# A change to a kernel

A Trainium2 kernel in raw Bass. Each change is traced through the code before it is run; then its result is given, and at the end why.

## The inputs

The reference program's inputs, by name, type and shape:

~~~text
x: float32 [16, 128, 512]
ctx_1024: float32 [16, 2048, 512]
L0_xattn_wq: float32 [512, 512]
L0_xattn_bq: float32 [512]
L0_xattn_wk: float32 [512, 512]
L0_xattn_bk: float32 [512]
L0_xattn_wv: float32 [512, 512]
L0_xattn_bv: float32 [512]
L0_xattn_wo: float32 [512, 512]
L0_xattn_bo: float32 [512]
L0_attn_in_proj_w: float32 [2048, 512]
L0_attn_conv_w: float32 [1024, 4]
L0_attn_conv_b: float32 [1024]
L0_attn_x_proj_w: float32 [64, 1024]
L0_attn_dt_proj_w: float32 [1024, 32]
L0_attn_dt_proj_b: float32 [1024]
L0_attn_A_log: float32 [1024, 16]
L0_attn_D: float32 [1024]
L0_attn_out_proj_w: float32 [512, 1024]
L0_attn_mlp_w1: float32 [2048, 512]
L0_attn_mlp_b1: float32 [2048]
L0_attn_mlp_w2: float32 [512, 2048]
L0_attn_mlp_b2: float32 [512]
L0_attn_norm1_w: float32 [512]
L0_ffn_cond: float32 [4, 2048, 256]
L0_ffn_mask: float32 [4, 2048]
L0_ffn_W_shared: float32 [512, 512]
L0_ffn_W_expert: float32 [512, 512]
L0_ffn_W_gate: float32 [512, 7]
L0_ffn_bias: float32 [512]
~~~

## The kernel

This version passes the check below. Parts that the changes do not touch are left out, as marked.

~~~python
from contextlib import ExitStack
import numpy as np
import concourse.bass as bass
from concourse import mybir
F32 = mybir.dt.float32
F32R = mybir.dt.float32r
ALU = mybir.AluOpType
ACT = mybir.ActivationFunctionType
AX = mybir.AxisListType
P = 128
LN_EPS = 1e-5
RMS_EPS = 1e-6
class Chain:
    def __init__(self, eng, sem):
        self.eng, self.sem, self.base, self.n = eng, sem, 0, 0
# ... lines 16 to 24 left out
def cross_attention(nc, x, wq_t, bq, ctx_t, wk_t, wv_t, bk, bv, bo, q_dram, attn_dram, x_dram, heads, semaphores):
# ... lines 26 to 47 left out
    with ExitStack() as ctx:
        def sb(name, shape, dt=F32):
            return ctx.enter_context(nc.sbuf_tensor(name, shape, dt))
        def sem(name):
            return semaphores.enter_context(nc.semaphore(name))
# ... lines 53 to 118 left out
        def block_cols(s):
            return slice(s * block_keys, (s + 1) * block_keys)
        def head_rows(j):
            return slice(j * hd, (j + 1) * hd)
# ... lines 123 to 186 left out
        def run_gpsimd(pool):
# ... lines 188 to 195 left out
            def low_part(n, slot):
                pool.wait_ge(c_hi_ready, n + 1)
                pool.tensor_tensor(c_lo[:, slot], c_raw[:], c_hi[:, slot].bitcast(F32),
                                   ALU.subtract).then_inc(c_lo_ready, 1)
# ... lines 200 to 222 left out
        def run_scalar(act):
            act.sem_inc(v_ready, chunks)
            def high_queries(i):
                for b in range(group):
                    act.wait_ge(turned, i * group + b + 1)
                    act.copy(xn_hi[i % 2][:, :, b * P:(b + 1) * P],
# ... lines 229 to 244 left out
            def batch(i):
                for s in range(blocks):
# ... lines 247 to 251 left out
                    for r in range(per_block):
# ... lines 253 to 257 left out
                        act.copy(v_sb[:, s * per_block + r, :], value_bank(s, r)).then_inc(v_ready, 1)
                for t in range(tiles):
# ... lines 260 to 266 left out
                    if t == 0:
                        act.wait_ge(proj_ready, (i + 1) * blocks * 2 * chunks)
                        act.copy(v_sb[:, tiles - 1, :], value_bank(blocks - 1, per_block - 1)).then_inc(v_ready, 1)
            with act.Fori(0, batches) as i:
                batch(i)
        def run_vector(dve):
# ... lines 273 to 277 left out
            def split_weights(n, loaded, hi, lo):
                dve.wait_ge(loaded, 16)
                raw = v_sb[:, n * chunks:(n + 1) * chunks, :]
                dve.tensor_copy(hi[:], raw).then_inc(weights_high, 1)
                dve.wait_ge(weights_high, n + 1)
                dve.tensor_tensor(lo[:], raw, hi[:].bitcast(F32), ALU.subtract).then_inc(weights_split, 1)
# ... lines 284 to 286 left out
            def normalise(i):
# ... lines 288 to 299 left out
                for b in range(group):
                    ins = dve.tensor_scalar(xn[:, b, :], x_sb[i][:, b, :], moments[:, b, 0:1],
                                            rstd[:, b:b + 1], ALU.subtract, ALU.mult)
                ins.then_inc(xn_ready, 1)
            def low_queries(i):
                for b in range(group):
                    cols = slice(b * P, (b + 1) * P)
                    dve.wait_ge(xn_hi_ready, i * group + b + 1)
                    dve.tensor_tensor(xn_lo[i % 2][:, :, cols], turned_ps[:, b, :].rearrange("p (k t) -> p k t", t=P),
                                      xn_hi[i % 2][:, :, cols].bitcast(F32), ALU.subtract).then_inc(xn_lo_ready, 1)
# ... lines 310 to 314 left out
            dve.tensor_tensor(wq_lo, wq, wq_hi.bitcast(F32), ALU.subtract).then_inc(wq_split, 1)
# ... lines 316 to 324 left out
            def split_queries(i):
# ... lines 326 to 328 left out
                dve.tensor_tensor(q_lo[:], q_raw[:], q_hi[:].bitcast(F32), ALU.subtract).then_inc(q_split, 1)
            def low_keys(n, s, g):
                dve.wait_ge(k_hi_ready, n * chunks + g + 1)
                dve.scalar_tensor_tensor(k_lo[:, g, block_cols(s)], proj[:, g % 2, :], bk_sb[:, g:g + 1],
                                         k_hi[:, g, block_cols(s)].bitcast(F32), ALU.add, ALU.subtract
# ... lines 334 to 341 left out
            def divide(i, g):
                n = i * chunks + g
                qs = slice(g * queries, (g + 1) * queries)
# ... lines 345 to 401 left out
        def run_tensor(pe):
# ... lines 403 to 413 left out
            def project_queries(i, g):
                if i * chunks + g >= 2:
                    pe.wait_ge(q_ready, i * chunks + g - 1)
                cols = slice(g * P, (g + 1) * P)
# ... lines 418 to 448 left out
            def project_k(i, s, g, first):
# ... lines 450 to 459 left out
                gs = slice(g * P, (g + 1) * P)
# ... lines 461 to 464 left out
            def project_v(i, s, r, part=None):
# ... lines 466 to 474 left out
                rs = slice(r * P, (r + 1) * P)
# ... lines 476 to 495 left out
            def score_tile(i, t):
                ts = slice(t * P, (t + 1) * P)
# ... lines 498 to 582 left out
def mamba(nc, x, attn_dram, wo_t, w_in_t, conv_w, conv_b, w_x_t, w_dt_t, dt_b, a_log, d_skip,
# ... lines 584 to 592 left out
    T = group * seq
    pairs = inner_chunks // 2
    SG = 2
    groups = states // SG
    units = groups * pairs
    rows = rank + 2 * states
    half = inner_chunks // 2
    LAST_PAIR_AT = units - groups
    assert seq == P and inner_chunks == 2 * chunks == 8 and rows == 64 and pairs == 4 and taps == 4
    assert steps % 2 == 0 and rank % 32 == 0
    PE_HEADS, PE_OUT_LAST, PE_TURN, PE_IN_X, PE_X, PE_DT = (0, 2), 3, 6, (8, 9, 10, 12), 16, (18, 21)
    PE_IN_Z, PE_OUT = (13, 14, 15, 17, 22, 23, 25, 26), (27, 29, 31)
    POOL_DT_U1, POOL_DT_H1, POOL_DT_U2, POOL_DT_U3, POOL_RSTD, POOL_OUT = 0, 3, 6, 8, 5, 11
    POOL_LOW = (26, 31)
    POOL_DT_H0 = 30
# ... lines 608 to 614 stand in the diff
    POOL_C, POOL_C_LAST = (10, 11, 12, 17, 19), (9, 12, 26, 28)
    C_BEHIND = 2
    bc_dram = nc.dram_tensor("bc_scratch", (steps, 2 * states, T), F32).ap()
    with ExitStack() as ctx:
        def sb(name, shape, dt=F32):
            return ctx.enter_context(nc.sbuf_tensor(name, shape, dt))
        def psum(name, shape):
            return ctx.enter_context(nc.psum_tensor(name, shape, F32))
        def sem(name):
            return semaphores.enter_context(nc.semaphore(name))
        xn = sb("b_xn", [P, 2, group, width])
        conv_w_sb, conv_b_sb = sb("b_conv_w", [P, inner_chunks, taps]), sb("b_conv_b", [P, inner_chunks])
        a_neg, d_sb = sb("b_a", [P, inner_chunks, states]), sb("b_d", [P, inner_chunks])
        ident = sb("b_ident", [P, P])
        zeros = sb("b_zeros", [P, SG * 2 * group])
# ... lines 630 to 703 left out
        def wait_for_c_product(eng, i, m):
            if m in on_pool(i):
                eng.wait_ge(y_part_pool, i * len(POOL_C) + on_pool(i).index(m) + 1)
# ... lines 707 to 716 left out
        def run_sync(sp, store_last, wait_for_scores, load_first):
# ... lines 718 to 721 left out
            for half_k in range(2):
                wait_for_scores(half_k)
                ks = slice(half_k * chunks // 2, (half_k + 1) * chunks // 2)
                sp.dma_start(wo[:, ks], wo_v[:, ks]).then_inc(wo_loaded, 16)
# ... lines 726 to 796 left out
        def run_gpsimd(pool, in_last_step):
# ... lines 798 to 812 left out
            def norm_rstd(j):
# ... lines 814 to 818 left out
                pool.tensor_tensor(shift_ln[:], zeros[:, 0:group], shift_ln[:], ALU.subtract).then_inc(shift_ready, 1)
# ... lines 820 to 825 left out
            def rounding_error(j, h):
                pool.wait_ge(rounded, j * 2 + h + 1)
                pool.tensor_tensor(e_neg[h], e_neg[h], e_round[h], ALU.subtract).then_inc(low_ready, 1)
# ... lines 829 to 838 left out
            def make_dt_u(j, par, p):
                pool.wait_ge(dt_ready, j * 2 + p // 2 + 1)
                pool.wait_ge(u_ready, j + 1)
                pair = slice(2 * p, 2 * p + 2)
# ... lines 843 to 846 left out
            def body(i, par, first, last):
                j = i + 1
                for m in range(units):
# ... lines 850 to 871 left out
                    if not last:
                        if m == POOL_RSTD:
                            norm_rstd(j)
                        if m in POOL_LOW:
                            rounding_error(j, POOL_LOW.index(m))
# ... lines 877 to 883 left out
        def run_scalar(act, in_last_step, attention_done):
# ... lines 885 to 904 left out
            def take_turned(j):
                for b in range(group):
                    act.wait_ge(turned, j * group + b + 1)
                    act.copy(xn_t[:, :, b * P:(b + 1) * P],
# ... lines 909 to 916 left out
            def silu_u(j, par):
                for h in range(2):
                    act.wait_ge(x_taken, j * pairs + (h + 1) * (pairs // 2))
                    hc = slice(h * half, (h + 1) * half)
                    ins = act.activation(u[:, par, hc, :], u[:, par, hc, :], ACT.Silu)
                ins.then_inc(u_ready, 1)
            def take_z(j, par, n):
                act.wait_ge(z_product, j * pairs + n + 1)
                act.copy(gate[par][:, 2 * n:2 * n + 2, :],
# ... lines 926 to 929 left out
            def take_dbc(j, first):
# ... lines 931 to 933 left out
                act.copy(dt_low[0:rank, :], work[0:rank, 0, 0:T])
                act.copy(bc_rows[rank:rows, :], work[rank:rows, 0, 0:T]).then_inc(dbc_ready, 1)
# ... lines 936 to 944 left out
            def exp_of_abs(j, h):
                act.wait_ge(abs_ready, j * 2 + h + 1)
                act.activation(e_neg[h], e_neg[h], ACT.Exp, scale=-1.0).then_inc(exp_ready, 1)
            def round_sum(j, h):
                act.wait_ge(exp_ready, j * 2 + h + 1)
                act.activation(e_round[h], e_neg[h], ACT.Copy, bias=1.0).then_inc(one_added, 1)
                act.wait_ge(one_added, j * 2 + h + 1)
                act.activation(e_round[h], e_round[h], ACT.Copy, bias=-1.0).then_inc(rounded, 1)
# ... lines 953 to 960 left out
                ins.then_inc(y_begun, 1)
            def front(j, par):
                layernorm(j, par)
                take_turned(j)
                act.wait_ge(x_half_loaded, X_HALF_LOADED)
                for n in range(pairs):
                    tap(j, par, n)
                act.wait_ge(loaded, LOADED)
                act.activation(a_neg[:], a_neg[:], ACT.Exp).then_inc(a_ready, 1)
                silu_u(j, par)
                take_z(j, par, 0)
                take_dbc(j, True)
                take_t(j, par, 0)
                exp_of_abs(j, 0)
# ... lines 975 to 982 stand in the diff
                for m in range(units):
                    p, g = m // groups, m % groups
                    if m in Y_BEGIN:
                        if first and m == Y_BEGIN[0]:
                            attention_done(act)
                        begin_sums(i, par, p)
                    if not first or m >= 2:
                        k, n = (i, m - 2) if m >= 2 else (i - 1, units + m - 2)
                        if n in on_pool(k):
                            act.wait_ge(scanned, k * units + n + 1)
                        else:
                            wait_for_c_product(act, k, n)
                    if m % (units // 2) == 0:
                        act.wait_ge(dt_ready, i * 2 + p // 2 + 1)
                    slot = decay[:, m % 2].rearrange("p (q t) -> p q t", t=seq)
                    act.copy(slot[:, :, 0], zeros[:])
                    for s in range(SG):
                        for cc in range(2):
                            c, q = 2 * p + cc, (s * 2 + cc) * group
# ... lines 1002 to 1008 stand in the diff
                    if first:
                        if m in ACT_FIRST_Z:
                            take_z(i, par, 1 + ACT_FIRST_Z.index(m))
                    else:
                        if m == ACT_SQUARES:
                            take_squares(i - 1)
                        if m == ACT_SCALE:
                            scale_out(i - 1)
                    if last:
                        in_last_step(m)
                        continue
                    if m == ACT_XN:
                        layernorm(j, 1 - par)
                    if m == ACT_XN_T:
                        take_turned(j)
                    if m in ACT_TAP:
                        tap(j, 1 - par, ACT_TAP.index(m))
# ... lines 1026 to 1029 left out
                    if m in ACT_ABS:
                        take_t(j, 1 - par, ACT_ABS.index(m))
                    if m in ACT_EXP:
                        exp_of_abs(j, ACT_EXP.index(m))
                    if m in ACT_ROUND:
                        round_sum(j, ACT_ROUND.index(m))
                    if m == ACT_LOG0:
                        log(j, 0)
                    if m in ACT_Z:
                        take_z(j, 1 - par, ACT_Z.index(m))
# ... lines 1040 to 1042 left out
        def run_vector(dve, divide_last):
# ... lines 1044 to 1067 left out
            def rounding_error(j, h):
                dve.wait_ge(rounded, j * 2 + h + 1)
                dve.tensor_tensor(e_neg[h], e_neg[h], e_round[h], ALU.subtract).then_inc(low_ready, 1)
# ... lines 1071 to 1079 left out
            def end_pair(i, par, p):
                dve.wait_ge(summed, i * units + (p + 1) * groups + 4)
                dve.wait_ge(gate_ready, i + 1)
                pair = slice(2 * p, 2 * p + 2)
# ... lines 1084 to 1087 left out
                dve.wait_ge(xn_ready, t + 1)
                if not last:
                    dve.wait_ge(dt_ready, t * 2 + 4)
                for b in range(group):
                    dve.wait_ge(out_ready, t * group + b + 1)
                    dve.tensor_tensor(mix[:, b, :], work[:, b, :], xn[:, par, b, :], ALU.add).then_inc(sum_ready, 1)
            def front(j, par):
                chain.base, chain.n = 0, 0
                for b in range(group):
                    add_heads(j, b, 2 - b)
                divide_last()
                dve.wait_ge(x_half_loaded, X_HALF_LOADED)
                for n in range(pairs):
                    convolve(j, par, n)
                dve.wait_ge(a_ready, 1)
# ... lines 1103 to 1109 stand in the diff
                chain.base, chain.n = (i + 1) * FRONT_LINKS, 0
                for m in range(units):
                    p, g = m // groups, m % groups
                    dve.wait_ge(decay_ready, i * units + m + 1)
                    dve.wait_ge(drive_ready, i * units + m + 1)
                    increments = drive[:, m % 4].rearrange("p n c t -> p (n c t)")
                    state = increments if m in on_pool(i) else decay[:, m % 2]
                    dve.tensor_tensor_scan(state, decay[:, m % 2], increments,
                                           0.0, ALU.mult, ALU.add).then_inc(scanned, 1)
                    if g == 0:
                        if p > 0:
                            end_pair(i, par, p - 1)
                        elif not first:
                            end_pair(i - 1, 1 - par, pairs - 1)
                    if m not in on_pool(i):
                        dve.wait_ge(scanned, i * units + m + 1)
                        if p == 0:
                            dve.wait_ge(bc_loaded[g], i * 32 + 32)
                        dve.tensor_tensor(drive[:, m % 4],
                                          decay[:, m % 2].rearrange("p (n c t) -> p n c t", c=2, t=T),
                                          bc[:, g, 1].unsqueeze(2).to_broadcast([P, SG, 2, T]),
# ... lines 1131 to 1136 stand in the diff
                        add_heads(j, DVE_X1.index(m), 2)
                    if m in DVE_CONV:
                        convolve(j, 1 - par, DVE_CONV.index(m))
                if not last:
                    assert chain.n == FRONT_LINKS, chain.n
            run_steps(dve, front, body, lambda: end_pair(steps - 1, 1, pairs - 1))
            return lambda: add_input(steps - 1, 1, True)
        def run_tensor(pe, values_last):
            pe.sem_inc(summed, 4)
            pe.wait_ge(ready, 7)
            pe.wait_ge(wo_loaded, WO_LOADED)
            def project_heads(j, b, first):
                if b == 0:
                    pe.wait_ge(attn_loaded, j * 16 + 16)
                    if not first:
# ... lines 1152 to 1234 left out
            def body(i, par, first, last):
                j = i + 1
                for m in range(units):
# ... lines 1238 to 1247 left out
                    if not last:
                        if m in PE_HEADS:
                            project_heads(j, PE_HEADS.index(m), False)
                        if m == PE_TURN:
                            turn(j, 1 - par)
                        if m in PE_IN_X:
                            project_in_x(j, PE_IN_X.index(m))
                        if m == PE_X:
                            project_x(j, 1 - par)
                        if m in PE_DT:
                            project_dt(j, PE_DT.index(m))
                        if m in PE_IN_Z:
                            project_in_z(j, PE_IN_Z.index(m) // 2, PE_IN_Z.index(m) % 2)
                    if m in PE_OUT:
                        project_out(i, par, PE_OUT.index(m), last)
# ... lines 1263 to 1265 left out
            return lambda: project_out(steps - 1, 1, pairs - 1, True), sum_added
        return run_sync, run_gpsimd, run_scalar, run_vector, run_tensor
def feed_forward(nc, x1_dram, zm_dram, w1_t, b1, w2_t, b2, norm_w, w_gate, w_shared_t, w_expert_t, bias, out, semaphores):
    batches, _, width = x1_dram.shape
    hidden = w2_t.shape[0]
    gates = w_gate.shape[1]
    chunks, hidden_chunks = width // P, hidden // P
    group = 2
    steps = batches // group
    T = group * P
    LOWEST = -3.4e38
    LAG = 3
    GATES_READY = 3
    piece = 2
    pieces = hidden_chunks // piece
# ... lines 1281 to 1286 stand in the diff
        def sb(name, shape, dt=F32):
            return ctx.enter_context(nc.sbuf_tensor(name, shape, dt))
        def psum(name, shape):
            return ctx.enter_context(nc.psum_tensor(name, shape, F32))
        def sem(name):
            return semaphores.enter_context(nc.semaphore(name))
        mix = sb("c_mix", [P, group, width])
        b2_sb, norm_sb, bias_sb = sb("c_b2", [P, width]), sb("c_norm", [P, width]), sb("c_bias", [P, width])
        w_g, w_g_parts = sb("c_w_g", [P, chunks, gates]), sb("c_w_g_parts", [P, chunks, 2, 8], F32R)
        mean_sq = sb("c_mean_sq", [P, group])
        rms_rstd, rstd = sb("c_rms_rstd", [P, group]), sb("c_rstd", [P, group])
        stats, moments = sb("c_stats", [P, group, 6]), sb("c_moments", [P, group, 2])
        top = sb("c_top", [P, group, 8])
        neg_top, exps, exp_sum = sb("c_neg_top", [P, group]), sb("c_exps", [P, group, 8]), sb("c_exp_sum", [P, group])
        two, two_sum, token_weight = sb("c_two", [P, group, 2]), sb("c_two_sum", [P, group]), sb("c_tw", [P, group])
        wait_taker = sb("c_wait_taker", [P, 1])
        w1_hi = sb("c_w1_hi", [P, chunks, hidden], F32R)
        with nc.sbuf_tensor("c_w1_raw", [P, chunks, hidden], F32) as w1_raw:
# ... lines 1305 to 1309 left out
        logits, b1_sb = sb("c_logits", [P, group, 8]), sb("c_b1", [P, hidden_chunks])
        zm = sb("c_zm", [P, 2, group, width])
        zm_hi, zm_lo = sb("c_zm_hi", [P, chunks, T], F32R), sb("c_zm_lo", [P, chunks, T], F32R)
        w2_hi = sb("c_w2_hi", [P, hidden_chunks, width], F32R)
        with nc.sbuf_tensor("c_w2_raw", [P, hidden_chunks, width], F32) as w2_raw:
            pass
        w2_lo = sb("c_w2_lo", [P, hidden_chunks, width], F32R)
        w_s_hi = sb("c_w_s_hi", [P, chunks, width], F32R)
        with nc.sbuf_tensor("c_w_s_raw", [P, chunks, width], F32) as w_s_raw:
            pass
        w_s_lo = sb("c_w_s_lo", [P, chunks, width], F32R)
        w_e_hi = sb("c_w_e_hi", [P, chunks, width], F32R)
        with nc.sbuf_tensor("c_w_e_raw", [P, chunks, width], F32) as w_e_raw:
            pass
        w_e_lo = sb("c_w_e_lo", [P, chunks, width], F32R)
        with nc.sbuf_tensor("c_squares", [P, width], F32) as squares_raw:
            pass
        xf_hi, xf_lo = sb("c_xf_hi", [P, chunks, T], F32R), sb("c_xf_lo", [P, chunks, T], F32R)
        h_hi = sb("c_h_hi", [P, 4, T], F32R)
        with nc.sbuf_tensor("c_h", [P, 4, T], F32) as h:
            pass
        h_lo = sb("c_h_lo", [P, 4, T], F32R)
        xf = sb("c_xf", [P, group, width])
        out_sb = x1 = xf
        squares = squares_raw[:]
        acc = psum("c_acc", [P, group, 512])
        experts_ps = psum("c_experts_ps", [P, 2, 512])
        turned_ps = psum("c_turned_ps", [P, group, 512])
        ring = psum("c_ring", [P, 2, 512])
        ready = sem("c_ready")
        zm_loaded, x1_loaded = sem("c_zm_loaded"), sem("c_x1_loaded")
        w1_loaded = (sem("c_w1_even_loaded"), sem("c_w1_odd_loaded"))
        w2_loaded = (sem("c_w2_even_loaded"), sem("c_w2_odd_loaded"))
        consts_loaded, experts_loaded = sem("c_consts_loaded"), sem("c_experts_loaded")
        b1_loaded, w1_high = sem("c_b1_loaded"), sem("c_w1_high")
        w1_split, w2_high, w2_split = sem("c_w1_split"), sem("c_w2_high"), sem("c_w2_split")
        zm_turned, zm_hi_ready, zm_lo_ready = sem("c_zm_turned"), sem("c_zm_hi_ready"), sem("c_zm_lo_ready")
        h_product, h_ready = sem("c_h_product"), sem("c_h_ready")
        h_hi_ready, h_lo_ready = sem("c_h_hi_ready"), sem("c_h_lo_ready")
        h_used = sem("c_h_used")
        zm_biased = sem("c_zm_biased")
        mix_ready, squared, rms_ready = sem("c_mix_ready"), sem("c_squared"), sem("c_rms")
        x2_ready = sem("c_x2_ready")
        moments_ready, rstd_ready, xf_ready = sem("c_moments_ready"), sem("c_rstd_ready"), sem("c_xf_ready")
        xf_turned, xf_hi_ready, xf_lo_ready = sem("c_xf_turned"), sem("c_xf_hi_ready"), sem("c_xf_lo_ready")
        experts_high, experts_split = sem("c_experts_high"), sem("c_experts_split")
        gate_ready, gate_taken, w_g_split = sem("c_gate_ready"), sem("c_gate_taken"), sem("c_w_g_split")
        logits_ready, exp_ready = sem("c_logits_ready"), sem("c_exp_ready")
        ffn_ready, ffn_taken = sem("c_ffn_ready"), sem("c_ffn_taken")
        out_stored = sem("c_out_stored")
        dve_order = sem("c_dve_order")
        x1_v, zm_v, out_v = (t.rearrange("(s b) t d -> s t b d", b=group) for t in (x1_dram, zm_dram, out))
        def run_steps(eng, body):
            body(0, 0, True, False)
# ... lines 1364 to 1370 left out
        def piece_cols(n):
            return slice(n * piece * P, (n + 1) * piece * P)
        def piece_rows(n):
            return slice(n * piece, (n + 1) * piece)
        def load_w2(sp, n):
            sp.dma_start(w2_raw[:, piece_rows(n), :], w2_v[:, piece_rows(n), :]).then_inc(w2_loaded[n % 2], 16)
        def load_first(sp, wait_for_scan, wait_for_sum):
            for n in range(pieces):
# ... lines 1379 to 1387 left out
        def high_w1(act, m):
            if m in ACT_HIGH:
                n = ACT_HIGH.index(m)
                act.wait_ge(w1_loaded[n % 2], (n // 2 + 1) * 16)
                act.copy(w1_hi[:, :, piece_cols(n)], w1_raw[:, :, piece_cols(n)]).then_inc(w1_high, 1)
        def low_w1(pool, n):
            cols = piece_cols(n)
            pool.wait_ge(w1_high, n + 1)
            pool.tensor_tensor(w1_lo[:, :, cols], w1_raw[:, :, cols], w1_hi[:, :, cols].bitcast(F32),
                               ALU.subtract).then_inc(w1_split, 1)
        def first_low_w1(pool, m):
            if m in POOL_LOW:
                low_w1(pool, POOL_LOW.index(m))
        def run_sync(sp, store_last_zm):
# ... lines 1402 to 1404 left out
            for n in range(2, pieces):
# ... lines 1406 to 1411 left out
            sp.dma_start(w_s_raw[:], w_shared_t.rearrange("(k p) o -> p k o", p=P)).then_inc(experts_loaded, 16)
            sp.dma_start(x1[:], x1_v[0]).then_inc(x1_loaded, 16)
            for dst, src in ((w_g[:], w_gate.rearrange("(k p) o -> p k o", p=P)),
                             (w_e_raw[:], w_expert_t.rearrange("(k p) o -> p k o", p=P))):
                sp.dma_start(dst, src).then_inc(experts_loaded, 16)
# ... lines 1417 to 1427 left out
            for b in range(group):
                sp.wait_ge(ffn_taken, (steps - 1) * group + b + 2)
                sp.dma_start(out_v[steps - 1, :, b], out_sb[:, b]).then_inc(out_stored, 16)
            sp.wait_ge(out_stored, 16 * (steps + group))
        CONSTS_LOADED, EXPERTS_LOADED = 3 * 16, 3 * 16
        def run_gpsimd(pool, weigh_last):
            pool.memset(ident[:], 0.0).then_inc(ready, 1)
            pool.memset(eps_ln[:], LN_EPS).then_inc(ready, 1)
            pool.memset(eps_rms[:], RMS_EPS).then_inc(ready, 1)
            pool.memset(minus_half[:], -0.5).then_inc(ready, 1)
            pool.memset(logits[:], LOWEST).then_inc(ready, 1)
            pool.wait_ge(ready, 5)
            pool.affine_select(out=ident[:], in_=ident[:], compare_op=ALU.not_equal, fill=1.0, base=0,
                               pattern=[[-1, P]], channel_multiplier=1).then_inc(ready, 1)
            for n in range(len(POOL_LOW), pieces):
                low_w1(pool, n)
            def low_w2(n):
                rows = piece_rows(n)
                pool.wait_ge(w2_high, n + 1)
                pool.tensor_tensor(w2_lo[:, rows, :], w2_raw[:, rows, :], w2_hi[:, rows, :].bitcast(F32),
                                   ALU.subtract).then_inc(w2_split, 1)
            low_w2(0)
            low_w2(1)
# ... lines 1451 to 1456 stand in the diff
                        ks = slice(2 * n, 2 * n + 2)
                        pool.wait_ge(experts_high, 2 * e + n + 1)
                        pool.tensor_tensor(lo[:, ks, :], raw[:, ks, :], hi[:, ks, :].bitcast(F32),
                                           ALU.subtract).then_inc(experts_split, 1)
            def make_rstd(n, out, variance, eps, done, at=slice(0, group)):
                pool.tensor_tensor(out[:, at], variance, eps[:, at], ALU.add).then_inc(done, 1)
                pool.wait_ge(done, n * 2 + 1)
                pool.tensor_tensor(out[:, at], out[:, at], minus_half[:, at], ALU.pow).then_inc(done, 1)
            def tail(t):
                ones = [slice(b, b + 1) for b in range(group)]
                for b in range(group):
                    pool.wait_ge(squared, t * group + b + 1)
                    make_rstd(t + b, rms_rstd, mean_sq[:, ones[b]], eps_rms, rms_ready, ones[b])
                for b in range(group):
                    pool.wait_ge(moments_ready, t + b + 1)
                    make_rstd(t + b, rstd, moments[:, ones[b], 1], eps_ln, rstd_ready, ones[b])
            def body(t, par, first, last):
                pool.wait_ge(consts_loaded, CONSTS_LOADED)
                pool.wait_ge(zm_turned, (t + 1) * group)
# ... lines 1476 to 1482 stand in the diff
                pool.wait_ge(squared, (t + 1) * group)
                make_rstd(t, rms_rstd, mean_sq[:], eps_rms, rms_ready)
                pool.wait_ge(moments_ready, t + 1)
                make_rstd(t, rstd, moments[:, :, 1], eps_ln, rstd_ready)
            run_steps(pool, body)
        def run_scalar(act, take_last_squares, scale_last):
            act.sem_inc(h_ready, 2)
            def take_zm(i):
                for b in range(group):
                    act.wait_ge(zm_turned, i * group + b + 1)
                    act.copy(zm_hi[:, :, b * P:(b + 1) * P],
                             turned_ps[:, b, :].rearrange("p (k t) -> p k t", t=P)).then_inc(zm_hi_ready, 1)
            def take_squares(t):
                for b in range(group):
                    act.wait_ge(mix_ready, t * group + b + 1 + group)
                    act.activation(squares, mix[:, b, :], ACT.Square, scale=float(width) ** -0.5,
                                   accum_out=mean_sq[:, b:b + 1]).then_inc(squared, 1)
                    act.wait_ge(squared, t * group + b + 1)
            def take_xf(t):
                for b in range(group):
                    act.wait_ge(xf_turned, t * group + b + 1)
                    cols, turned = slice(b * P, (b + 1) * P), turned_ps[:, b, :].rearrange("p (k t) -> p k t", t=P)
                    act.copy(xf_hi[:, :, cols], turned).then_inc(xf_hi_ready, 1)
            def exponentials(t):
                act.wait_ge(logits_ready, t + 1)
                for b in range(group):
# ... lines 1509 to 1514 stand in the diff
            def body(i, par, first, last):
                for m in range(hidden_chunks):
                    act.wait_ge(h_product, i * hidden_chunks + m + 1)
                    act.wait_ge(h_used, i * hidden_chunks + m + 1)
# ... lines 1519 to 1526 stand in the diff
                    if m == ACT_XF:
                        take_xf(i - 1)
                    if m == ACT_EXP:
                        exponentials(i - 1)
                if not last:
                    take_zm(i + 1)
            def tail(t):
                take_squares(t)
                take_xf(t)
                for b in range(group):
                    act.wait_ge(logits_ready, t + b + 1)
                    act.activation(exps[:, b, :], top[:, b, :], ACT.Exp, bias=neg_top[:, b:b + 1],
                                   accum_out=exp_sum[:, b:b + 1]).then_inc(exp_ready, 1)
            run_steps(act, body)
            tail(steps - 1)
        def run_vector(dve, add_last_input):
            chain = Chain(dve, dve_order)
            dve.sem_inc(h_lo_ready, 4)
            dve.sem_inc(mix_ready, group)
            dve.sem_inc(ffn_taken, 1)
            dve.wait_ge(ready, 6)
            TAIL_LINKS = group + 11
# ... lines 1549 to 1566 stand in the diff
                    dve.wait_ge(zm_hi_ready, i * group + b + 1)
                    dve.tensor_tensor(zm_lo[:, :, cols], turned_ps[:, b, :].rearrange("p (k t) -> p k t", t=P),
                                      zm_hi[:, :, cols].bitcast(F32), ALU.subtract).then_inc(zm_lo_ready, 1)
            def split_h(i, m):
                n = i * hidden_chunks + m
                dve.wait_ge(h_ready, n + 1 + 2)
                dve.wait_ge(h_used, n + 1)
                dve.tensor_copy(h_hi[:, m % 4, :], h[:, m % 4, :]).then_inc(h_hi_ready, 1)
                dve.wait_ge(h_hi_ready, n + 1)
                dve.tensor_tensor(h_lo[:, m % 4, :], h[:, m % 4, :], h_hi[:, m % 4, :].bitcast(F32),
                                  ALU.subtract).then_inc(h_lo_ready, 1)
            def add_mlp(t, par):
                dve.wait_ge(h_used, (t + 1) * hidden_chunks + 4)
                dve.wait_ge(ffn_taken, t * group + 1)
                dve.wait_ge(zm_biased, t + 1)
# ... lines 1582 to 1599 left out
            def make_xf(t):
                dve.wait_ge(rstd_ready, t * 2 + 2)
                dve.wait_ge(out_stored, t * 16 + 16)
                for b in range(group):
                    ins = dve.tensor_scalar(xf[:, b, :], mix[:, b, :], moments[:, b, 0:1], rstd[:, b:b + 1],
                                            ALU.subtract, ALU.mult)
# ... lines 1606 to 1609 left out
            def split_xf(t, b):
                cols = slice(b * P, (b + 1) * P)
                dve.wait_ge(xf_hi_ready, t * group + b + 1)
                dve.tensor_tensor(xf_lo[:, :, cols], turned_ps[:, b, :].rearrange("p (k t) -> p k t", t=P),
                                  xf_hi[:, :, cols].bitcast(F32), ALU.subtract).then_inc(xf_lo_ready, 1)
            def take_gate(t):
                dve.wait_ge(gate_ready, t + 1)
                parts = turned_ps[:, 0, 0:group * 16].rearrange("p (b n e) -> p b n e", n=2, e=8)
                chain(dve.tensor_copy(logits[:, :, 0:gates], parts[:, :, 0, 0:gates]))
                dve.tensor_tensor(logits[:, :, 0:gates], logits[:, :, 0:gates], parts[:, :, 1, 0:gates], ALU.add
# ... lines 1620 to 1624 left out
                chain(ins)
                dve.tensor_scalar(neg_top[:], top[:, :, 0], -1.0, None, ALU.mult).then_inc(logits_ready, 1)
            def weigh(t):
                dve.wait_ge(exp_ready, t + 1)
                chain(dve.reciprocal(exp_sum[:], exp_sum[:]))
                chain(dve.tensor_tensor(two[:], exps[:, :, 0:2], exp_sum[:].unsqueeze(2).to_broadcast([P, group, 2]),
                                        ALU.mult))
                chain(dve.tensor_reduce(two_sum[:], two[:], AX.X, ALU.add))
                chain(dve.reciprocal(two_sum[:], two_sum[:]))
                chain(dve.tensor_tensor(two[:], two[:], two_sum[:].unsqueeze(2).to_broadcast([P, group, 2]), ALU.mult))
                chain(dve.tensor_reduce(token_weight[:], two[:], AX.X, ALU.add))
            def finish(t, b):
                dve.wait_ge(ffn_ready, t * group + b + 1)
                chain(dve.scalar_tensor_tensor(out_sb[:, b, :], experts_ps[:, 1, :], token_weight[:, b:b + 1],
                                               mix[:, b, :], ALU.mult, ALU.add))
# ... lines 1640 to 1659 stand in the diff
                        dve.wait_ge(consts_loaded, CONSTS_LOADED)
                    if m == DVE_X2:
                        make_x2(i - 1)
                    if m == DVE_XF:
                        make_xf(i - 1)
                    if m == DVE_LOW:
                        for b in range(group):
                            split_xf(i - 1, b)
                    if m == DVE_GATE:
                        take_gate(i - 1)
                    if m == DVE_WEIGHTS:
                        weigh(i - 1)
                    if m in DVE_OUT:
                        finish(i - 1, DVE_OUT.index(m))
                assert chain.n == (0 if first else TAIL_LINKS), chain.n
                if not last:
                    split_zm(i + 1)
            def tail(t, par):
                ones = [slice(b, b + 1) for b in range(group)]
                def add(b):
                    dve.wait_ge(h_used, (t + 1) * hidden_chunks + 4 - (2 if b == 0 else 0))
# ... lines 1681 to 1694 left out
                def normalise(b):
                    dve.wait_ge(rstd_ready, (t + b) * 2 + 2)
                    dve.wait_ge(out_stored, t * 16 + 16)
                    dve.tensor_scalar(xf[:, b, :], mix[:, b, :], moments[:, b, 0:1], rstd[:, b:b + 1],
                                      ALU.subtract, ALU.mult).then_inc(xf_ready, 1)
# ... lines 1700 to 1702 left out
                def choose(b):
                    dve.wait_ge(gate_ready, t + b + 1)
                    parts = turned_ps[:, b, 0:16].rearrange("p (n e) -> p n e", e=8)
                    chain(dve.tensor_copy(logits[:, b, 0:gates], parts[:, 0, 0:gates]))
                    dve.tensor_tensor(logits[:, b, 0:gates], logits[:, b, 0:gates], parts[:, 1, 0:gates], ALU.add
# ... lines 1708 to 1747 left out
        def run_tensor(pe, project_last_out, sum_added):
# ... lines 1749 to 1759 left out
            def first_product(i, m, first):
                if m == 0:
                    pe.wait_ge(zm_lo_ready, (i + 1) * group)
                if first and m % piece == 0:
                    pe.wait_ge(w1_split, m // piece + 1)
                pe.wait_ge(h_ready, i * hidden_chunks + m + 1)
                cols = slice(m * P, (m + 1) * P)
# ... lines 1767 to 1771 left out
            def second_product(i, m, first):
# ... lines 1773 to 1776 left out
                if first and m % piece == 0:
                    pe.wait_ge(w2_split, m // piece + 1)
                pe.wait_ge(h_lo_ready, i * hidden_chunks + m + 1 + 4)
                for b in range(group):
                    rows = slice(b * P, (b + 1) * P)
                    for n, (a, w) in enumerate(((h_hi, w2_hi), (h_lo, w2_hi), (h_hi, w2_lo))):
                        ins = pe.matmul(acc[:, b, :], a[:, m % 4, rows], w[:, m, :], start=(m == 0 and n == 0),
                                        stop=(m == hidden_chunks - 1 and n == 2))
# ... lines 1785 to 1791 left out
            def gate(t):
                pe.wait_ge(w_g_split, GATES_READY)
                pe.wait_ge(xf_lo_ready, (t + 1) * group)
                for b in range(group):
                    cols, at = slice(b * P, (b + 1) * P), b * 16
                    for k in range(chunks):
                        pe.matmul(turned_ps[:, 0, at:at + 16], xf_hi[:, k, cols],
                                  w_g_parts[:, k].rearrange("p n e -> p (n e)"), start=(k == 0), stop=False)
                    for k in range(chunks):
                        ins = pe.matmul(turned_ps[:, 0, at:at + 8], xf_lo[:, k, cols], w_g_parts[:, k, 0, :],
                                        start=False, stop=(k == chunks - 1))
                ins.then_inc(gate_ready, 1)
            def shared(t, b):
                pe.wait_ge(ffn_taken, t * group + b + 1)
                pe.wait_ge(experts_split, 4)
                cols = slice(b * P, (b + 1) * P)
                for n, (a, w) in enumerate(((xf_hi, w_s_hi), (xf_hi, w_s_lo), (xf_lo, w_s_hi))):
# ... lines 1809 to 1811 left out
            def expert(t, b):
                cols = slice(b * P, (b + 1) * P)
                for n, (a, w) in enumerate(((xf_hi, w_e_hi), (xf_hi, w_e_lo), (xf_lo, w_e_hi))):
# ... lines 1815 to 1820 left out
            def body(i, par, first, last):
                for m in range(hidden_chunks):
# ... lines 1823 to 1831 left out
                    if m in PE_SHARED:
                        shared(i - 1, PE_SHARED.index(m))
                    if m in PE_EXPERT:
                        expert(i - 1, PE_EXPERT.index(m))
# ... lines 1836 to 1838 left out
                for m in range(hidden_chunks - LAG, hidden_chunks):
                    second_product(i, m, first)
            def tail(t):
                def last_products(b):
                    for m in range(hidden_chunks - LAG, hidden_chunks):
                        pe.wait_ge(h_lo_ready, t * hidden_chunks + m + 1 + 4)
                        for n, (a, w) in enumerate(((h_hi, w2_hi), (h_lo, w2_hi), (h_hi, w2_lo))):
                            ins = pe.matmul(acc[:, b, :], a[:, m % 4, b * P:(b + 1) * P], w[:, m, :], start=False,
                                            stop=(m == hidden_chunks - 1 and n == 2))
# ... lines 1848 to 1853 left out
                def gate_one(b):
                    cols = slice(b * P, (b + 1) * P)
                    pe.wait_ge(xf_lo_ready, t * group + b + 1)
                    for k in range(chunks):
                        pe.matmul(turned_ps[:, b, 0:16], xf_hi[:, k, cols],
                                  w_g_parts[:, k].rearrange("p n e -> p (n e)"), start=(k == 0), stop=False)
                    for k in range(chunks):
                        ins = pe.matmul(turned_ps[:, b, 0:8], xf_lo[:, k, cols], w_g_parts[:, k, 0, :],
# ... lines 1862 to 1869 left out
                def expert_high(b):
# ... lines 1871 to 1873 left out
                    products(tail_banks(b)[1], b, ((xf_hi, w_e_hi), (xf_hi, w_e_lo)), True, False)
                def experts_rest(b):
                    shared_ps, expert_ps = tail_banks(b)
                    products(expert_ps, b, ((xf_lo, w_e_hi),), False, True).then_inc(ffn_ready, 1)
                    products(shared_ps, b, ((xf_hi, w_s_hi), (xf_hi, w_s_lo), (xf_lo, w_s_hi)), True, True
# ... lines 1879 to 1968 left out
~~~

## The check

Each version is built for the chip and then run in the instruction-level simulator with its race detector on. The run must end, and the outputs must be finite and agree with the reference within bounds. A version can fail by a data race, a semaphore race, a deadlock, NaN or inf, wrong values, a read of memory that it has not written, or a refusal by the build. The simulator fills memory that was never written with NaN and refuses most reads of bytes that still belong to an earlier tile.

## Change 1, to the kernel above

~~~diff
--- before.py
+++ after.py
@@ -608,7 +608,7 @@
     ACT_LOG1, ACT_SQUARES, ACT_XN, ACT_XN_T, ACT_SCALE, ACT_TAP, ACT_U = 1, 8, 7, 9, 13, (11, 12, 14, 16), 17
     ACT_Z, ACT_DBC, ACT_ABS, ACT_EXP = (18, 20, 26, 29), 19, (22, 25), (23, 28)
     ACT_ROUND, ACT_LOG0, ACT_GATE = (24, 30), 27, 4
-    ACT_FIRST_Z = (0, 1, 2)
+    ACT_FIRST_Z, ACT_FIRST_LOG1 = (0, 1, 2), 3
     DVE_SUM, DVE_X1, DVE_CONV = 5, (2, 4), (11, 12, 13, 15)
     Y_BEGIN = (2, 10, 18, 26)
     LATE_GROUPS = 3
@@ -975,8 +975,6 @@
                 round_sum(j, 0)
                 take_t(j, par, 1)
                 log(j, 0)
-                exp_of_abs(j, 1)
-                round_sum(j, 1)
                 act.wait_ge(a_ready, 2)
             def body(i, par, first, last):
                 j = i + 1
@@ -1002,7 +1000,10 @@
                             ins = act.activation(slot[:, q:q + group, 1:], by_batch(dt[:, par, c, :])[:, :, 1:], ACT.Exp,
                                                  scale=a_neg[:, c, g * SG + s:g * SG + s + 1])
                     ins.then_inc(decay_ready, 1)
-                    if m == ACT_LOG1:
+                    if first and m == ACT_FIRST_LOG1 - 2:
+                        exp_of_abs(i, 1)
+                        round_sum(i, 1)
+                    if m == (ACT_FIRST_LOG1 if first else ACT_LOG1):
                         log(i, 1)
                     if m == ACT_GATE:
                         silu_gate(i, par)
@@ -1103,7 +1104,6 @@
                 dve.tensor_scalar(a_neg[:], a_neg[:], -1.0, None, ALU.mult).then_inc(a_ready, 1)
                 rounding_error(j, 0)
                 first_dt(j, par)
-                rounding_error(j, 1)
                 assert chain.n == FRONT_LINKS
             def body(i, par, first, last):
                 j = i + 1
@@ -1131,6 +1131,8 @@
                                           ALU.mult).then_inc(y_part, 1)
                     if not first and m == DVE_SUM:
                         add_input(i - 1, 1 - par, False)
+                    if first and m == 1:
+                        rounding_error(i, 1)
                     if last:
                         continue
                     if m in DVE_X1:
@@ -1281,6 +1283,7 @@
     assert gates == 7 and steps % 2 == 0
     PE_TURN, PE_GATE, PE_SHARED, PE_EXPERT = 6, 8, (9, 12), (11, 13)
     ACT_SQUARES, ACT_XF, ACT_EXP, ACT_SCALE = 1, 7, 10, 2
+    ACT_EXPERTS = (12, 13, 14, 15)
     ACT_HIGH, POOL_LOW, LATE = (8, 9, 10, 11, 12, 13, 14, 15), (14, 17, 20, 23), 25
     DVE_ADD, DVE_X2, DVE_XF, DVE_LOW, DVE_GATE, DVE_WEIGHTS, DVE_OUT = 0, 3, 5, 7, 9, 11, (11, 14)
     with ExitStack() as ctx:
@@ -1451,6 +1454,12 @@
             weigh_last()
             for n in range(2, pieces):
                 low_w2(n)
+            def clear_gate():
+                pool.memset(w_g_parts[:].bitcast(F32), 0.0).then_inc(w_g_split, 1)
+            def low_gate():
+                pool.wait_ge(w_g_split, 2)
+                pool.tensor_tensor(w_g_parts[:, :, 1, 0:gates], w_g[:], w_g_parts[:, :, 0, 0:gates].bitcast(F32),
+                                   ALU.subtract).then_inc(w_g_split, 1)
             def low_experts():
                 for e, (raw, hi, lo) in enumerate(((w_s_raw, w_s_hi, w_s_lo), (w_e_raw, w_e_hi, w_e_lo))):
                     for n in range(2):
@@ -1476,7 +1485,9 @@
                 pool.tensor_tensor(zm[:, par], zm[:, par], b2_sb[:].unsqueeze(1).to_broadcast([P, group, width]),
                                    ALU.add).then_inc(zm_biased, 1)
                 if first:
+                    clear_gate()
                     low_experts()
+                    low_gate()
                 if last:
                     tail(t)
                     return
@@ -1509,6 +1520,17 @@
                     ins = act.activation(exps[:, b, :], top[:, b, :], ACT.Exp, bias=neg_top[:, b:b + 1],
                                          accum_out=exp_sum[:, b:b + 1])
                 ins.then_inc(exp_ready, 1)
+            def high_w2(n):
+                act.wait_ge(w2_loaded[n % 2], (n // 2 + 1) * 16)
+                act.copy(w2_hi[:, piece_rows(n), :], w2_raw[:, piece_rows(n), :]).then_inc(w2_high, 1)
+            def high_expert(n):
+                act.wait_ge(experts_loaded, EXPERTS_LOADED)
+                raw, hi = ((w_s_raw, w_s_hi), (w_e_raw, w_e_hi))[n // 2]
+                ks = slice(n % 2 * 2, n % 2 * 2 + 2)
+                act.copy(hi[:, ks, :], raw[:, ks, :]).then_inc(experts_high, 1)
+            def high_gate():
+                act.wait_ge(w_g_split, 1)
+                act.copy(w_g_parts[:, :, 0, 0:gates], w_g[:]).then_inc(w_g_split, 1)
             take_zm(0)
             take_last_squares()
             act.wait_ge(b1_loaded, 16)
@@ -1519,8 +1541,14 @@
                     act.activation(h[:, m % 4, :], ring[:, m % 2, 0:T], ACT.Gelu,
                                    bias=b1_sb[:, m:m + 1]).then_inc(h_ready, 1)
                     if first:
+                        if m % piece == 0 and m // piece + 2 < pieces:
+                            high_w2(m // piece + 2)
                         if m == ACT_SCALE:
                             scale_last()
+                        if m in ACT_EXPERTS:
+                            high_expert(ACT_EXPERTS.index(m))
+                        if m == ACT_EXPERTS[-1]:
+                            high_gate()
                         continue
                     if m == ACT_SQUARES:
                         take_squares(i - 1)
@@ -1549,18 +1577,6 @@
             def high_w2(n):
                 dve.wait_ge(w2_loaded[n % 2], (n // 2 + 1) * 16)
                 dve.tensor_copy(w2_hi[:, piece_rows(n), :], w2_raw[:, piece_rows(n), :]).then_inc(w2_high, 1)
-            def high_experts():
-                dve.wait_ge(experts_loaded, EXPERTS_LOADED)
-                for raw, hi in ((w_s_raw, w_s_hi), (w_e_raw, w_e_hi)):
-                    for n in range(2):
-                        dve.tensor_copy(hi[:, 2 * n:2 * n + 2, :], raw[:, 2 * n:2 * n + 2, :]).then_inc(experts_high, 1)
-            def split_gate():
-                dve.memset(w_g_parts[:].bitcast(F32), 0.0).then_inc(w_g_split, 1)
-                dve.wait_ge(w_g_split, 1)
-                dve.tensor_copy(w_g_parts[:, :, 0, 0:gates], w_g[:]).then_inc(w_g_split, 1)
-                dve.wait_ge(w_g_split, 2)
-                dve.tensor_tensor(w_g_parts[:, :, 1, 0:gates], w_g[:], w_g_parts[:, :, 0, 0:gates].bitcast(F32),
-                                  ALU.subtract).then_inc(w_g_split, 1)
             def split_zm(i):
                 for b in range(group):
                     cols = slice(b * P, (b + 1) * P)
@@ -1640,20 +1656,15 @@
                 dve.tensor_tensor(out_sb[:, b, :], out_sb[:, b, :], experts_ps[:, 0, :], ALU.add
                                   ).then_inc(ffn_taken, 1)
             split_zm(0)
+            high_w2(0)
             add_last_input()
-            for n in range(2):
-                high_w2(n)
+            high_w2(1)
             def body(i, par, first, last):
                 if not first:
                     chain.base, chain.n = (i - 1) * TAIL_LINKS, 0
                 for m in range(hidden_chunks):
                     split_h(i, m)
                     if first:
-                        if m % piece == 0 and m // piece + 2 < pieces:
-                            high_w2(m // piece + 2)
-                        if m == hidden_chunks - 1:
-                            high_experts()
-                            split_gate()
                         continue
                     if m == DVE_ADD:
                         add_mlp(i - 1, 1 - par)
~~~

### Trace

1. The diff, in order.
- Mamba constants: `ACT_FIRST_LOG1 = 3` is added.
- ACT front: `exp_of_abs(j, 1)` and `round_sum(j, 1)` leave. They return in `body` at first, m == 1. `log(i, 1)` moves from m == 1 to m == 3 in the first step only. Buffers are `e_neg[1]` and `e_round[1]`; semaphores are `exp_ready`, `one_added`, `rounded`.
- DVE: `rounding_error(j, 1)` moves from the front to the end of unit 1 (`low_ready`).
- Feed-forward: `ACT_EXPERTS = (12, 13, 14, 15)`.
- Pool gets `clear_gate` and `low_gate` (`w_g_parts`, `w_g_split`).
- ACT gets `high_w2` for n = 2..7, `high_expert` and `high_gate`.
- DVE loses `high_experts`, `split_gate` and the in-loop `high_w2`. It runs `high_w2(0)` before `add_last_input()` and `high_w2(1)` after it.

2. Does the moved softplus half deadlock? ACT unit 1 signals `decay_ready` 2 and then waits `abs_ready` 2. The unchanged `take_t(j, par, 1)` in the front comes before that. ACT unit 1 then raises `exp_ready` to 2, `one_added` to 2 and `rounded` to 2. DVE at m = 1 needs `decay_ready` 2, given before the rounding, and `drive_ready` 2 from Pool. After its C product it waits `rounded` 2 and raises `low_ready` to 2. ACT unit 2 waits for the C product of unit 0, and unit 3 for that of unit 1. The unit-1 product is issued on DVE ahead of the rounding. `log(i, 1)` at m = 3 follows. No printed line forms a cycle. The body of `log` is left out.

3. Does anything need the second `dt` half before ACT unit 3? ACT itself asks for `dt_ready` 2 only at m = 16 (`m % (units // 2) == 0`, units = 32). Pool's `POOL_DT_H1` is 3. If Pool blocks there, ACT unit 3 still needs only DVE's unit 1, which needs drive 2, already made. For the later steps the counts run on from 2: `rounded` 3 and 4 at ACT m = 24 and 30. The e buffers' placement is in left-out lines.

4. `w_g_split` by hand: Pool memset makes it 1. ACT `high_gate` waits 1, copies and makes it 2. Pool waits 2, subtracts and makes it 3. PE waits `GATES_READY = 3`. Each value has one possible source. The memset and the later Pool write to half 1 are ordered by the round trip through ACT. The read of `w_g` by ACT follows `act.wait_ge(experts_loaded, EXPERTS_LOADED)` in `high_expert` (48, all three loads). Pool inherits that order. Operands are SBUF throughout, so the bar on PSUM does not stop Pool. Closed.

5. `experts_high` reaches 1, 2, 3, 4 from ACT at m = 12, 13, 14, 15. The indices are n // 2 = 0, 0, 1, 1 and slices 0:2, 2:4, 0:2, 2:4. Pool's `2 * e + n + 1` asks for the same order. Pool waits for `high_gate` only after `low_experts`, and ACT waits for `clear_gate`, issued before `low_experts`. No cycle.

6. DVE runs `high_w2(0)` ahead of `add_last_input()`. Could `w2_loaded[0]` depend on that addition? `load_first` takes `wait_for_sum`, but lines 1379 to 1387 are left out. The bytes under `w2_hi` that the earlier phase may still use cannot be placed either. No finding here.

7. `w2_high` now has two incrementing engines. DVE order: `split_zm(0)`, `high_w2(0)`, `add_last_input()`, `high_w2(1)`, then `split_h(0, 0)`. ACT order: `take_zm(0)`, `take_last_squares()`, b1, then m = 0: Gelu, and `high_w2(2)`, since `m % piece == 0 and m // piece + 2 < pieces` gives n = 2. Pool asks `pool.wait_ge(w2_high, n + 1)`, so 2 for `low_w2(1)`. Can ACT's increment for piece 2 come before DVE's for piece 1?

8. The waits ahead of ACT's `high_w2(2)`:
- `h_product` 1 from PE, whose `first_product(0, 0)` waits `zm_lo_ready` 2 (DVE `split_zm`, before `high_w2(0)`), `w1_split` 1 (Pool) and `h_ready` 1 (met by `act.sem_inc(h_ready, 2)`).
- `h_used` 1. `add_mlp` waits `(t + 1) * hidden_chunks + 4`, which shows a head start of 4, so m = 0 needs no second product.
- The last squares, which can depend at most on `add_last_input()`, still in front of `high_w2(1)`.
- `w2_loaded[0]` ≥ 32, a sync DMA; the waits of its issuing loop are in left-out lines.

None of the printed ones is a completion of DVE's `high_w2(1)`. The first tie to it is at m = 4: `h_used` 5 needs `second_product(0, 0)`, which needs `h_lo_ready` 5, which DVE produces in `split_h(0, 0)` after `high_w2(1)`. Pieces 2 (m = 0) and 3 (m = 2) both come before that tie.

9. Consequence: after `high_w2(0)` the count is 1. The second increment may be DVE's piece 1 or ACT's piece 2. With the latter, `pool.wait_ge(w2_high, 2)` passes and `pool.tensor_tensor(w2_lo[:, rows, :], w2_raw[:, rows, :], w2_hi...)` for rows 2:4 reads `w2_hi` that DVE has not written. It would also overwrite `w2_raw` if, as the allocation suggests, `w2_lo` takes the same bytes. The skill page "Trainium Architecture — The Big Picture" states that engines run in parallel and synchronize only through semaphores, so the queues give no order between DVE and ACT. Previously every `high_w2` sat on DVE, in one order. The wait for 3 suffers similarly between pieces 2, 1 and 3.

10. Does Pool restore order? `low_w2(0)` and `low_w2(1)` precede `weigh_last()`, and ACT's Gelu at m = 0 waits on none of them. `w1_split` 1 comes from `first_low_w1`, earlier still. The ambiguity stands.

11. Weighing: the gate, expert and softplus moves close on printed waits. The `w2_high` counter shared by DVE and ACT does not. The threshold of 2 can be met by different increments, whatever the timing of one run. An unordered read of `w2_hi` follows from it, but the semaphore fault is its cause and is likely to be met first. The left-out sync waits could only rescue this by tying the load of piece 2 to `w2_high` 2. The forecast is a semaphore race on `w2_high`.

Verdict before the run: it fails with a semaphore race (chance of passing: 20 in 100).

### Result

The version failed with a semaphore race.

~~~text
SemaphoreRace: Activation (I-4496) increments semaphore 223:c_w2_high from 2 to 3 and is not ordered after Pool (I-1665)'s wait for it >= 2, which can be met by DVE (I-7943) (incremented it to 2) and also by this update: on hardware the wait may pass after either.
~~~

## Trying a fix

Steps 7 to 9 found it: Pool's wait for `w2_high` >= 2 may count Activation's piece 2 in place of DVE's piece 1. The repair can place Activation's increment after both of DVE's. A wait for n does so on the existing counter.

~~~diff
--- before.py
+++ after.py
@@ -1523,4 +1523,5 @@
             def high_w2(n):
                 act.wait_ge(w2_loaded[n % 2], (n // 2 + 1) * 16)
+                act.wait_ge(w2_high, n)
                 act.copy(w2_hi[:, piece_rows(n), :], w2_raw[:, piece_rows(n), :]).then_inc(w2_high, 1)
             def high_expert(n):
~~~

Activation now raises `w2_high` to 3 only after DVE's two increments, and later pieces follow its own count. The new tie could deadlock only if DVE's `high_w2(1)` needed Activation beyond m = 0; Pool already needs that piece before `weigh_last()`, and Activation's `scale_last()` at m = 2 likely needs that call. The left-out sync loads, and the bytes under the early `high_w2(0)`, remain the risk. A pass is likelier than not. Chance of passing: 77 in 100.

The patched version passed the check.

The run confirms that the added wait removes the race and makes no deadlock; the patched version was not run on a chip. It cures the fault and keeps every moved part. It gives up the overlap of Activation's piece 2 with DVE's `high_w2(1)`. For later pieces it also waits for Activation's own previous copy. The forecast's link from `scale_last()` to `weigh_last()` rests on left-out lines.

## Why change 1 failed

The message names one missing order: Activation's increment does not come after Pool's wait, which it could meet in place of DVE's. Ordering such an increment after the increments that the wait counts is also enough, and neither order held here. In the kernel before the change DVE alone ran every `high_w2`, so its queue order fixed each count. The architecture page states that engines synchronize only through semaphores. So a chip may take the early pass: Pool would subtract a stale `w2_hi` and write `w2_lo`, likely over `w2_raw` (not run).

The trace in hindsight. Steps 7 and 8 decided it: two incrementing engines, and no printed tie from `high_w2(1)` to ACT before m = 4. The recount holds: `h_used` 5, `h_lo_ready` 5, `w2_loaded[0]` 32.

Step 8's "can depend at most on `add_last_input()`" was a guess about left-out code, and a tie through the sync loads was left open. The message settles both for the reported pair: no order exists. Step 8 also calls m = 4 the first tie. Even if `scale_last()` needs `weigh_last()`, as the try supposes from left-out lines, that gives no tie at m = 2 in the changed kernel: Pool's wait for `w2_high` >= 2 ahead of that call can be met by Activation's piece 2, and `scale_last()` stands after `high_w2(3)` in Activation's queue anyway. Step 6's doubt about `high_w2(0)` placed before `add_last_input()` is settled for the checker, since the patched version keeps that order. The gate, expert and softplus moves pass there too.

To carry over. When part of a series of increments moves to another engine, check for every wait on that counter whether the new engine's increment could stand in for one still due from the old engine. Look for an order that puts the moved increment after that wait, or after the increments that the wait counts.
